# A change to a kernel

A Trainium2 kernel in Tile for eight cores. Each change is traced through the code before it is run; then its result is given, and at the end why.

## The inputs

From the reference program:

~~~python
kernel_name = 'mk_prb_d1_jaxref_r4_ecfbfb'
def setup_float32(seed: int=0):
    np.random.seed(seed)
    _w = jnp.asarray
    def _L0_attn_setup():
        import jax, jax.numpy as jnp
        import numpy as np
        DIM = 512
        HIDDEN = 704
        EPS = 1e-05
        key = jax.random.key(0)
        ks = jax.random.split(key, 8)
        B, T = (4, 512)
        x = jax.random.normal(ks[0], (B, T, DIM), dtype=jnp.float32)
        Wk = jax.random.normal(ks[1], (HIDDEN, DIM), dtype=jnp.float32) / np.sqrt(DIM)
        Wr = jax.random.normal(ks[2], (HIDDEN, DIM), dtype=jnp.float32) / np.sqrt(DIM)
        Wv = jax.random.normal(ks[3], (DIM, HIDDEN), dtype=jnp.float32) / np.sqrt(HIDDEN)
        time_mix_k = jnp.ones((DIM,), dtype=jnp.float32)
        time_mix_r = jnp.ones((DIM,), dtype=jnp.float32)
        time_decay = jax.random.uniform(ks[4], (HIDDEN,), dtype=jnp.float32, minval=-0.1, maxval=-0.01)
        ln_gamma = jnp.ones((DIM,), dtype=jnp.float32)
        ln_beta = jnp.zeros((DIM,), dtype=jnp.float32)
        return {'x': x, 'time_mix_k': time_mix_k, 'time_mix_r': time_mix_r, 'Wk': Wk, 'Wr': Wr, 'Wv': Wv, 'time_decay': time_decay, 'ln_gamma': ln_gamma, 'ln_beta': ln_beta}
    _L0_attn_in = _L0_attn_setup()
    def _L0_ffn_setup():
        import jax, jax.numpy as jnp
        import numpy as np
        key = jax.random.key(0)
        k1, k2, k3, k4, k5 = jax.random.split(key, 5)
        B, L, H, N = (2, 512, 512, 2048)
        x = jax.random.normal(k1, (B, L, H), dtype=jnp.float32)
        W0 = jax.random.normal(k2, (N, H), dtype=jnp.float32) * (1.0 / np.sqrt(H))
        bias0 = jax.random.normal(k3, (N,), dtype=jnp.float32) * 0.02
        W1 = jax.random.normal(k4, (H, N), dtype=jnp.float32) * (1.0 / np.sqrt(N))
        bias1 = jax.random.normal(k5, (H,), dtype=jnp.float32) * 0.02
        return {'x': x, 'W0': W0, 'bias0': bias0, 'W1': W1, 'bias1': bias1}
    _L0_ffn_in = _L0_ffn_setup()
    _d = {'L0_attn_x': _L0_attn_in['x'], 'L0_attn_time_mix_k': _L0_attn_in['time_mix_k'], 'L0_attn_time_mix_r': _L0_attn_in['time_mix_r'], 'L0_attn_Wk': _L0_attn_in['Wk'], 'L0_attn_Wr': _L0_attn_in['Wr'], 'L0_attn_Wv': _L0_attn_in['Wv'], 'L0_attn_time_decay': _L0_attn_in['time_decay'], 'L0_attn_ln_gamma': _L0_attn_in['ln_gamma'], 'L0_attn_ln_beta': _L0_attn_in['ln_beta'], 'L0_ffn_W0': _L0_ffn_in['W0'], 'L0_ffn_bias0': _L0_ffn_in['bias0'], 'L0_ffn_W1': _L0_ffn_in['W1'], 'L0_ffn_bias1': _L0_ffn_in['bias1']}
    _x0 = _d['L0_attn_x']
    _d['L0_attn_x'] = jax.random.normal(jax.random.fold_in(jax.random.key(0), 1), (4, 1024, 512), dtype=_x0.dtype)
    del _x0
    return _d
def setup_inputs():
    return {k: jnp.asarray(v).astype(jnp.bfloat16) for k, v in setup_float32(0).items()}
~~~

## The kernel

This version passes the check below.

~~~python
import math
from concourse import mybir
import concourse.bass as bass
from concourse.libnrt import (
    PhysicalAddress,
    get_dma_mask_from_physical,
    logical_to_physical_core_id,
)
F32 = mybir.dt.float32
BF = mybir.dt.bfloat16
AF = mybir.ActivationFunctionType
ALU = mybir.AluOpType
POOL = mybir.EngineType.Pool
SP = mybir.EngineType.SP
EPS = 1e-5
ARMS = 256
QUAD = ("core_b", "hbm")
def input_shard_spec():
    return {
        "L0_attn_x": (("core_a", "core_b"), "hbm", None),
        "L0_ffn_W0": (QUAD, None),
        "L0_ffn_bias0": (QUAD,),
        "L0_ffn_W1": (None, QUAD),
        "L0_attn_Wk": (None, QUAD),
        "L0_attn_Wr": (None, QUAD),
        "L0_attn_Wv": (QUAD, None),
    }
def route(arm, src_rank, dst_rank):
    base = arm.logical - arm.logical % 8
    dst = logical_to_physical_core_id(base + dst_rank, arm.node_id_4)
    src = logical_to_physical_core_id(base + src_rank, arm.node_id_4)
    pa = PhysicalAddress.from_phys(dst, node_id=arm.node_id_4)
    return dict(pid=pa.pnc, routing_id=pa.rid, dma_engine_mask=get_dma_mask_from_physical(src, dst))
def width(arm, src_rank, dst_rank):
    return bin(route(arm, src_rank, dst_rank)["dma_engine_mask"]).count("1")
def parts(arm, src_rank, dst_ranks, dsts, srcs, sems):
    ways = [route(arm, src_rank, d) for d in dst_ranks]
    mask = 0xFFFF
    for w in ways:
        mask &= w["dma_engine_mask"]
    bits = [b for b in range(16) if mask >> b & 1]
    n = len(ways)
    cut = [len(bits) * i // n for i in range(n + 1)]
    return [
        bass.RemoteDMATransfer(
            dma_engine_mask=sum(1 << b for b in bits[cut[i] : cut[i + 1]]),
            srcs=[srcs[i]],
            dsts=[bass.Dst(dsts[i], rid=w["routing_id"], pnc=w["pid"], write_sem=sems[i].sem)],
        )
        for i, w in enumerate(ways)
    ]
def kernel(tc, ins, outs):
    with tc.manual_schedule():
        body(tc, ins, outs)
def body(tc, ins, outs):
    nc = tc.nc
    out = outs[0]
    x = ins["L0_attn_x"]
    Wk, Wr, Wv = ins["L0_attn_Wk"], ins["L0_attn_Wr"], ins["L0_attn_Wv"]
    W0, W1 = ins["L0_ffn_W0"], ins["L0_ffn_W1"]
    o = out.rearrange("b t c -> (b t) c").rearrange("(r a p) c -> r p a c", r=8, p=128)
    G = [list(range(8))]
    HJ = [128] * 5 + [64]
    STORES = [(0, 0, 512, 2), (1, 0, 512, 2), (2, 0, 256, 1), (2, 256, 512, 1), (3, 0, 256, 1), (3, 256, 512, 2)]
    GRP = [[(0, 8)]] * 2 + [[(0, 4), (4, 8)]] * 3 + [[(0, 1), (1, 4), (4, 8)]]
    V, S_, T, P = nc.vector, nc.scalar, nc.tensor, nc.gpsimd
    with (
        tc.sbuf_pool(name="sb", bufs=1) as sb,
        tc.sbuf_pool(name="wk", bufs=4) as wk,
        tc.psum_pool(name="pm", bufs=5) as pm,
        tc.psum_pool(name="pt", bufs=3) as pt,
    ):
        def new(shape, dt, name):
            return sb.tile(shape, dt, name=name)
        xt = new([128, 4, 512], BF, "xt")
        prm, prb, b00 = new([32, 128], BF, "prm"), new([4, 128], BF, "prb"), new([128, 4], F32, "b00")
        w0s = new([128, 4, 512], BF, "w0s")
        wks, wrs = new([128, 6, 128], BF, "wks"), new([128, 6, 128], BF, "wrs")
        w1s, wvs = new([128, 4, 512], BF, "w1s"), new([128, 704], BF, "wvs")
        bc = new([128, 3, 512], BF, "bc")
        idn, warm = new([128, 128], BF, "idn"), new([128, 512], BF, "warm")
        nhalf, zst = new([128, 4], F32, "nhalf"), new([128, 4], F32, "zst")
        sout, sin = [new([128, 4], F32, f"sout{g}") for g in range(2)], [new([128, 4], F32, f"sin{g}") for g in range(2)]
        mv, rs, ve4 = new([128, 4, 2], F32, "mv"), new([128, 4], F32, "rs"), new([128, 4], F32, "ve4")
        xn = new([128, 4, 512], BF, "xn")
        pc, wd, ee = new([128, 32], F32, "pc"), new([128, 6], F32, "wd"), new([128, 6], F32, "ee")
        w0T = [new([128, 2052], BF, f"w0T{d}") for d in range(4)]
        w1T = [new([128, 2048], BF, f"w1T{d}") for d in range(4)]
        wkT, wrT, wvT = new([128, 2880], BF, "wkT"), new([128, 2880], BF, "wrT"), new([128, 3072], BF, "wvT")
        wko, wro, wvo = new([128, 704], BF, "wko"), new([128, 704], BF, "wro"), new([128, 768], BF, "wvo")
        xT, xs = new([128, 4, 512], BF, "xT"), new([128, 4, 512], BF, "xs")
        xk, xr = new([128, 4, 512], BF, "xk"), new([128, 4, 512], BF, "xr")
        edge, halo = new([128, 2, 4], BF, "edge"), new([128, 4], BF, "halo")
        land = new([128, 4, 8, 512], BF, "land")
        DT = new([128, 16, 512], BF, "DT")
        rk, S, rr, A = (new([128, 6, 512], BF, n) for n in ("rk", "S", "rr", "A"))
        bb, xb = new([128, 512], BF, "bb"), new([128, 4, 512], BF, "xb")
        xv = x[0].rearrange("(a p) c -> p a c", p=128)
        for a, q in ((0, nc.sync), (1, nc.scalar), (2, nc.sync)):
            q.dma_start(out=xt[:, a, :], in_=xv[:, a, :])
        nc.scalar.dma_start(out=w0s[:], in_=W0[:, :].rearrange("(a p) c -> p a c", p=128))
        nc.sync.dma_start(out=xt[:, 3, :], in_=xv[:, 3, :])
        V.memset(nhalf[:], -0.5)
        V.memset(warm[:], 0.0)
        tiny = wk.tile([128, 1], F32, name="tiny")
        S_.activation(tiny[:], nhalf[:, 0:1], AF.Gelu)
        P.memset(prm[:], 0.0)
        P.memset(idn[:], 0.0)
        P.affine_select(out=idn[:], in_=idn[:], pattern=[[-1, 128]], compare_op=ALU.not_equal, fill=1.0, base=0, channel_multiplier=1)
        td = ins["L0_attn_time_decay"]
        def load_kr(s, w):
            nc.sync.dma_start(out=s[:, 0:5, :], in_=w[0:640, :].rearrange("(a p) c -> p a c", p=128))
            nc.sync.dma_start(out=s[0:64, 5, :], in_=w[640:704, :])
        load_kr(wks, Wk)
        nc.sync.dma_start(out=prb[:], in_=ins["L0_ffn_bias0"][:].rearrange("(a p) -> a p", p=128))
        load_kr(wrs, Wr)
        nc.sync.dma_start(out=prm[0:4, :], in_=ins["L0_attn_time_mix_k"][:].rearrange("(a p) -> a p", p=128))
        nc.sync.dma_start(out=prm[4:8, :], in_=ins["L0_attn_time_mix_r"][:].rearrange("(a p) -> a p", p=128))
        nc.sync.dma_start(out=prm[8:13, :], in_=td[0:640].rearrange("(a p) -> a p", p=128))
        nc.sync.dma_start(out=prm[13:14, 0:64], in_=td[640:704].rearrange("(a p) -> a p", p=64))
        nc.sync.dma_start(out=wvs[:], in_=Wv[:, :])
        nc.sync.dma_start(out=w1s[:], in_=W1[:, :].rearrange("(a p) c -> p a c", p=128))
        for i, n in enumerate(("L0_attn_ln_gamma", "L0_attn_ln_beta", "L0_ffn_bias1")):
            nc.sync.dma_start(out=bc[:, i, :], in_=ins[n][:].rearrange("(o c) -> o c", o=1).to_broadcast([128, 512]))
        P.memset(zst[:], 0.0)
        for g in range(2):
            P.memset(sout[g][:], 0.0)
        P.memset(xs[:, :, 0:1], 0.0)
        P.memset(wvo[:, 640:768], 0.0)
        P.memset(A[:, 5, :], 0.0)
        P.memset(ee[:], math.e)
        pw = pm.tile([128, 512], F32, name="mm")
        for _ in range(8):
            T.matmul(pw[:], lhsT=warm[:, 0:128], rhs=warm[:], start=True, stop=True)
        shared = [halo[:], land[:], wkT[:], wrT[:], wvT[:]] + [t[:] for t in sin + w0T[1:] + w1T[1:]]
        with tc.collective(replica_groups=G, shared_outs=shared, sems=9 + sum(q[1] > 1 for g in GRP for q in g)) as cc_:
            s_k, s_st0, s_st1, s_r, s_v, s_w1, s_loc, s_w0, s_w023 = cc_.sems[0:9]
            s_state = [s_st0, s_st1]
            free = list(cc_.sems[9:])
            s_out = [[free.pop() if q[1] > 1 else None for q in g] for g in GRP]
            def quad(r, d):
                return r - r % 4 + (r + d) % 4
            def spread(arm, dst, src, sem):
                r = arm.logical % 8
                ds = (1, 2, 3, 0)
                n = src.shape[1]
                cc_.remote_dma_fused(parts(arm, r, [quad(r, d) for d in ds], [dst[:, r % 4 * n : r % 4 * n + n]] * 4, [src[:]] * 4, [sem] * 4), local_sem=s_loc)
            def rotate(arm, tiles, d, sem):
                r = arm.logical % 8
                cc_.remote_dma(tiles[d][:], tiles[0][:], remote_sem=sem, local_sem=s_loc, **route(arm, r, quad(r, d)))
            def stats(a):
                st = wk.tile([128, 6], F32, name="st")
                V.bn_stats(st[:], xt[:, a, :])
                V.bn_aggr(mv[:, a, :], st[:])
            def rstd(a0, a1):
                V.tensor_scalar(ve4[:, a0:a1], mv[:, a0:a1, 1], EPS, None, ALU.add)
                P.tensor_tensor(out=rs[:, a0:a1], in0=ve4[:, a0:a1], in1=nhalf[:, a0:a1], op=ALU.pow)
            def normalize(a):
                V.tensor_scalar(xn[:, a, :], xt[:, a, :], mv[:, a, 0:1], rs[:, a : a + 1], ALU.subtract, ALU.mult)
            stats(0)
            rstd(0, 1)
            stats(1)
            rstd(1, 2)
            normalize(0)
            stats(2)
            normalize(1)
            def w0_transposes(pp, c):
                for n in range(4):
                    T.transpose(pp[:, n * 128 : n * 128 + 128], w0s[:, n, c * 128 : c * 128 + 128], idn[:])
            def xn_transposes(pp, h, a):
                for c in range(4):
                    T.transpose(pp[:, c, a * 128 : a * 128 + 128], xn[:, 2 * h + a, c * 128 : c * 128 + 128], idn[:])
            def xT_copy(pp, h):
                V.tensor_copy(xT[:, :, h * 256 : h * 256 + 256], pp[:])
            def shift(h, pp):
                S_.copy(xs[:, :, h * 256 + 1 : h * 256 + 257 - h], pp[:, :, 0 : 256 - h])
            def kr_transposes(pp, s):
                for j, hj in enumerate(HJ):
                    T.transpose(pp[:, j * 128 : j * 128 + hj], s[0:hj, j, :], idn[0:hj, 0:hj])
            px0 = pm.tile([128, 4, 256], BF, name="mm")
            xn_transposes(px0, 0, 0)
            pp = pt.tile([128, 1024], BF, name="pt")
            for c in range(2):
                w0_transposes(pp[:, c * 512 : c * 512 + 512], c)
                S_.copy(w0T[0][:, c * 512 : c * 512 + 512], pp[:, c * 512 : c * 512 + 512])
            xn_transposes(px0, 0, 1)
            xT_copy(px0, 0)
            for c in (2, 3):
                pp = pt.tile([128, 512], BF, name="pt")
                w0_transposes(pp, c)
                (S_.copy if c == 2 else V.tensor_copy)(w0T[0][:, c * 512 : c * 512 + 512], pp[:])
            pp = pt.tile([128, 1024], BF, name="pt")
            kr_transposes(pp, wks)
            T.transpose(pp[:, 704:708], prb[0:4, :], idn[0:4, 0:4])
            S_.copy(w0T[0][:, 2048:2052], pp[:, 704:708])
            S_.copy(b00[:], pp[:, 704:708])
            shift(0, px0)
            stats(3)
            rstd(2, 4)
            V.tensor_copy(wko[:], pp[:, 0:704])
            normalize(2)
            normalize(3)
            def gelu(d, i, p, b0):
                S_.activation(DT[:, d * 4 + i, :], p[:], AF.Gelu, bias=b0[:, i : i + 1])
            def ffn1_mm(d, i, p, h0, h1):
                for c in range(4):
                    T.matmul(p[:, h0:h1], lhsT=w0T[d][:, c * 512 + i * 128 : c * 512 + i * 128 + 128], rhs=xT[:, c, h0:h1], start=c == 0, stop=c == 3)
            ps = [pm.tile([128, 512], F32, name="mm") for _ in range(4)]
            for i in range(4):
                ffn1_mm(0, i, ps[i], 0, 256)
            pp = pt.tile([128, 1024], BF, name="pt")
            kr_transposes(pp, wrs)
            S_.copy(wro[:], pp[:, 0:704])
            px1 = pm.tile([128, 4, 256], BF, name="mm")
            xn_transposes(px1, 1, 0)
            xn_transposes(px1, 1, 1)
            xT_copy(px1, 1)
            shift(1, px1)
            pp = pt.tile([128, 1024], BF, name="pt")
            T.transpose(pp[:, 0:32], prm[0:32, :], idn[0:32, 0:32])
            V.tensor_copy(edge[:, 1, :], xT[:, :, 1])
            V.tensor_copy(edge[:, 0, :], xT[:, :, 511])
            V.tensor_copy(pc[:], pp[:, 0:32])
            def w1_transposes(h):
                pp = pt.tile([128, 1024], BF, name="pt")
                for i in range(2):
                    for c in range(4):
                        n = 2 * h + i
                        T.transpose(pp[:, i * 512 + c * 128 : i * 512 + c * 128 + 128], w1s[:, c, n * 128 : n * 128 + 128], idn[:])
                return pp
            pv = pt.tile([128, 1024], BF, name="pt")
            for j, hj in enumerate(HJ):
                T.transpose(pv[0:hj, j * 128 : j * 128 + 128], wvs[:, j * 128 : j * 128 + hj], idn[:])
            p1 = w1_transposes(0)
            for i in range(4):
                ffn1_mm(0, i, ps[i], 256, 512)
                gelu(0, i, ps[i], b00)
            S_.copy(wvo[:, 0:640], pv[:, 0:640])
            S_.copy(wvo[0:64, 640:768], pv[0:64, 640:768])
            S_.copy(w1T[0][:, 0:1024], p1[:])
            for arm in tc.SwitchCoreId([POOL], n=ARMS):
                rotate(arm, w0T, 1, s_w0)
                spread(arm, wkT, wko, s_k)
            for arm in tc.SwitchCoreId([POOL], n=ARMS):
                r = arm.logical % 8
                if r % 2 == 0:
                    cc_.remote_dma_fused(parts(arm, r, [r + 1, r, r, r], [halo[:], halo[:], sin[0][:], sin[1][:]], [edge[:, 0, :], edge[:, 1, :], zst[:], zst[:]], [s_k, s_k, s_st0, s_st1]), local_sem=s_loc)
            cc_.wait_inc(s_w0, 16, acquire=[w0T[1][:]])
            cc_.wait_inc(s_k, 20, acquire=[wkT[:], halo[:]])
            P.tensor_tensor(out=wd[:], in0=ee[:], in1=pc[:, 8:14], op=ALU.pow)
            P.tensor_scalar(wd[:], wd[:], -1.0, None, ALU.mult)
            P.tensor_tensor(out=wd[:], in0=ee[:], in1=wd[:], op=ALU.pow)
            for arm in tc.SwitchCoreId([POOL], n=ARMS):
                spread(arm, wrT, wro, s_r)
                rotate(arm, w0T, 2, s_w023)
                rotate(arm, w0T, 3, s_w023)
                spread(arm, wvT, wvo, s_v)
            cc_.wait_inc(s_r, 16, acquire=[wrT[:]])
            cc_.wait_inc(s_w023, 32, acquire=[w0T[2][:], w0T[3][:]])
            def ffn1(d):
                b0 = wk.tile([128, 4], F32, name="b0")
                S_.copy(b0[:], w0T[d][:, 2048:2052])
                for i in range(4):
                    p = pm.tile([128, 512], F32, name="mm")
                    ffn1_mm(d, i, p, 0, 512)
                    gelu(d, i, p, b0)
            ffn1(1)
            p1 = w1_transposes(1)
            S_.copy(w1T[0][:, 1024:2048], p1[:])
            def mix(t, off):
                for c in range(4):
                    V.scalar_tensor_tensor(out=t[:, c, :], in0=xs[:, c, :], scalar=pc[:, off + c : off + c + 1], in1=xT[:, c, :], op0=ALU.mult, op1=ALU.add)
            d0 = wk.tile([128, 4], F32, name="d0")
            def fix(t, off):
                d1 = wk.tile([128, 4], F32, name="d1")
                V.tensor_tensor(out=d1[:], in0=d0[:], in1=pc[:, off : off + 4], op=ALU.mult)
                V.tensor_tensor(out=t[:, :, 0], in0=d1[:], in1=xT[:, :, 0], op=ALU.add)
            for h in range(2):
                hs = slice(h * 256, h * 256 + 256)
                V.tensor_tensor(out=xs[:, :, hs], in0=xs[:, :, hs], in1=xT[:, :, hs], op=ALU.subtract)
            mix(xk, 0)
            V.tensor_tensor(out=d0[:], in0=halo[:], in1=xT[:, :, 0], op=ALU.subtract)
            fix(xk, 0)
            mix(xr, 4)
            fix(xr, 4)
            def kr_mm(p, w, j, n, src, c):
                T.matmul(p, lhsT=w[:, c * 704 + j * 128 : c * 704 + j * 128 + n], rhs=src[:, c, :], start=c == 0, stop=c == 3)
            def project(w, src, fin):
                for j in range(5):
                    p = pm.tile([128, 512], F32, name="mm")
                    for c in range(4):
                        kr_mm(p[:], w, j, 128, src, c)
                    fin(j, p)
            project(wkT, xk, lambda j, p: S_.activation(rk[:, j, :], p[:], AF.Relu))
            p = pm.tile([128, 512], F32, name="mm")
            for c in range(4):
                kr_mm(p[0:64], wkT, 5, 64, xk, c)
                kr_mm(p[64:128], wrT, 5, 64, xr, c)
            S_.activation(rk[0:64, 5, :], p[0:64], AF.Relu)
            S_.copy(rr[0:64, 5, :], p[64:128])
            for g in range(2):
                cc_.wait_inc(s_state[g], 4, acquire=[sin[g][:]])
                for j in range(3 * g, 3 * g + 3):
                    hj = HJ[j]
                    V.tensor_tensor_scan(S[0:hj, j, :], wd[0:hj, j : j + 1].to_broadcast([hj, 512]), rk[0:hj, j, :], sin[g][0:hj, j - 3 * g : j - 3 * g + 1], ALU.mult, ALU.add)
                if g == 0:
                    V.tensor_copy(sout[g][:, 0:3], S[:, 0:3, 511])
                else:
                    V.tensor_copy(sout[g][:, 0:2], S[:, 3:5, 511])
                    V.tensor_copy(sout[g][0:64, 2:3], S[0:64, 5:6, 511])
                for arm in tc.SwitchCoreId([POOL], n=ARMS):
                    r = arm.logical % 8
                    if r % 2 == 0:
                        cc_.remote_dma_fused(parts(arm, r, [r + 1] * 4, [sin[g][:]] * 4, [sout[g][:]] * 4, [s_state[g]] * 4)[:1], local_sem=s_loc)
            for arm in tc.SwitchCoreId([POOL], n=ARMS):
                for d in range(1, 4):
                    rotate(arm, w1T, d, s_w1)
            project(wrT, xr, lambda j, p: S_.copy(rr[:, j, :], p[:]))
            for j, hj in enumerate(HJ):
                V.tensor_tensor(out=A[0:hj, j, :], in0=S[0:hj, j, :], in1=rr[0:hj, j, :], op=ALU.mult)
            P.tensor_tensor(out=bb[:], in0=bc[:, 1, :], in1=bc[:, 2, :], op=ALU.add)
            for a in range(4):
                P.tensor_tensor(out=xb[:, a, :], in0=xt[:, a, :], in1=bb[:], op=ALU.add)
            ffn1(2)
            ffn1(3)
            cc_.wait_inc(s_v, 16, acquire=[wvT[:]])
            cc_.wait_inc(s_w1, 48, acquire=[t[:] for t in w1T[1:]])
            wv4 = wvT[:].rearrange("p (a c) -> p a c", a=4)
            zs = {}
            def att(a):
                p = pt.tile([128, 4, 128], F32, name="pt")
                for j in range(6):
                    T.matmul(p[:], lhsT=A[:, j, a * 128 : a * 128 + 128], rhs=wv4[:, :, j * 128 : j * 128 + 128], start=j == 0, stop=j == 5)
                pf = p[:].rearrange("p a c -> p (a c)")
                st = wk.tile([128, 6], F32, name="st")
                m2 = wk.tile([128, 2], F32, name="m2")
                ve = wk.tile([128, 1], F32, name="ve")
                rs2 = wk.tile([128, 1], F32, name="rs2")
                V.bn_stats(st[:], pf)
                V.bn_aggr(m2[:], st[:])
                V.tensor_scalar(ve[:], m2[:, 1:2], EPS, None, ALU.add)
                P.tensor_tensor(out=rs2[:], in0=ve[:], in1=nhalf[:, 0:1], op=ALU.pow)
                def rest():
                    z = wk.tile([128, 512], BF, name="z")
                    V.tensor_scalar(z[:], pf, m2[:, 0:1], rs2[:], ALU.subtract, ALU.mult)
                    V.tensor_tensor(out=z[:], in0=z[:], in1=bc[:, 0, :], op=ALU.mult)
                    V.tensor_tensor(out=z[:], in0=z[:], in1=xb[:, a, :], op=ALU.add)
                    zs[a] = z
                return rest
            def ffn2(a, c0, c1):
                p = pm.tile([128, 512], F32, name="mm")
                for n in range(16):
                    T.matmul(p[:, 0 : c1 - c0], lhsT=DT[:, n, a * 128 : a * 128 + 128], rhs=w1T[n // 4][:, n % 4 * 512 + c0 : n % 4 * 512 + c1], start=n == 0, stop=n == 15)
                y = land[:, a, 0, c0:c1]
                V.tensor_tensor(out=y, in0=p[:, 0 : c1 - c0], in1=zs[a][:, c0:c1], op=ALU.add)
                return y
            def output(k, then=None):
                a, c0, c1, n = STORES[k]
                w = (c1 - c0) // n
                for i in range(n):
                    e0, e1 = c0 + i * w, c0 + i * w + w
                    y = ffn2(a, e0, e1)
                    if i == 0 and then:
                        then()
                    end = i == n - 1
                    for arm in tc.SwitchCoreId([POOL, SP] if end else [POOL], n=ARMS):
                        r = arm.logical % 8
                        if r:
                            sem = s_out[k][[q0 <= r < q1 for q0, q1 in GRP[k]].index(True)]
                            cc_.remote_dma(land[:, a, r, e0:e1], y, remote_sem=sem, local_sem=s_loc, **route(arm, r, 0))
                        elif end:
                            for g, (q0, q1) in enumerate(GRP[k]):
                                if q1 > 1:
                                    cc_.wait_inc(s_out[k][g], n * sum(width(arm, q, 0) for q in range(q0, q1) if q), acquire=[land[:, a, max(q0, 1) : q1, c0:c1]])
                                nc.sync.dma_start(out=o[q0:q1, :, a, c0:c1].rearrange("r p c -> p r c"), in_=land[:, a, q0:q1, c0:c1])
                        if end and k == len(STORES) - 1:
                            sent = sum(c[3] for c in STORES) * width(arm, r, 0) if r else 0
                            cc_.wait_inc(s_loc, (144 if r % 2 else 168) + sent, block_collective=True)
            rest = att(0)
            then = att(1)
            rest()
            for k in range(len(STORES)):
                output(k, then)
                then = att(k + 2) if k < 2 else None
~~~

## The check

Each version is built for the chip and then run in the instruction-level simulator with its race detector on. The run must end, and the outputs must be finite and agree with the reference within bounds. A version can fail by a data race, a semaphore race, a deadlock, NaN or inf, wrong values, a read of memory that it has not written, or a refusal by the build. The simulator fills memory that was never written with NaN and refuses most reads of bytes that still belong to an earlier tile. Tile gives a tile its slot at its first write; tiles of one tag take their slots in the order in which the code first writes them, while other ready work may be reordered; a deadlock over slots is found when the kernel is built.

## Change 1, to the kernel above

~~~diff
--- before.py
+++ after.py
@@ -96,10 +96,13 @@
         rk, S, rr, A = (new([128, 6, 512], BF, n) for n in ("rk", "S", "rr", "A"))
         bb, xb = new([128, 512], BF, "bb"), new([128, 4, 512], BF, "xb")
         xv = x[0].rearrange("(a p) c -> p a c", p=128)
-        for a, q in ((0, nc.sync), (1, nc.scalar), (2, nc.sync)):
-            q.dma_start(out=xt[:, a, :], in_=xv[:, a, :])
-        nc.scalar.dma_start(out=w0s[:], in_=W0[:, :].rearrange("(a p) c -> p a c", p=128))
-        nc.sync.dma_start(out=xt[:, 3, :], in_=xv[:, 3, :])
+        w0v = W0[:, :].rearrange("(a p) c -> p a c", p=128)
+        for a in range(2):
+            nc.sync.dma_start(out=xt[:, a, :], in_=xv[:, a, :])
+        for n in range(4):
+            nc.sync.dma_start(out=w0s[:, n, :], in_=w0v[:, n, :])
+        for a in range(2, 4):
+            nc.sync.dma_start(out=xt[:, a, :], in_=xv[:, a, :])
         V.memset(nhalf[:], -0.5)
         V.memset(warm[:], 0.0)
         tiny = wk.tile([128, 1], F32, name="tiny")
@@ -130,7 +133,7 @@
         P.memset(A[:, 5, :], 0.0)
         P.memset(ee[:], math.e)
         pw = pm.tile([128, 512], F32, name="mm")
-        for _ in range(8):
+        for _ in range(6):
             T.matmul(pw[:], lhsT=warm[:, 0:128], rhs=warm[:], start=True, stop=True)
         shared = [halo[:], land[:], wkT[:], wrT[:], wvT[:]] + [t[:] for t in sin + w0T[1:] + w1T[1:]]
         with tc.collective(replica_groups=G, shared_outs=shared, sems=9 + sum(q[1] > 1 for g in GRP for q in g)) as cc_:
@@ -153,51 +156,40 @@
                 V.bn_stats(st[:], xt[:, a, :])
                 V.bn_aggr(mv[:, a, :], st[:])
             def rstd(a0, a1):
-                V.tensor_scalar(ve4[:, a0:a1], mv[:, a0:a1, 1], EPS, None, ALU.add)
-                P.tensor_tensor(out=rs[:, a0:a1], in0=ve4[:, a0:a1], in1=nhalf[:, a0:a1], op=ALU.pow)
+                P.scalar_tensor_tensor(out=rs[:, a0:a1], in0=mv[:, a0:a1, 1], scalar=EPS, in1=nhalf[:, a0:a1], op0=ALU.add, op1=ALU.pow)
             def normalize(a):
                 V.tensor_scalar(xn[:, a, :], xt[:, a, :], mv[:, a, 0:1], rs[:, a : a + 1], ALU.subtract, ALU.mult)
+            def xn_transposes(pp, a):
+                for c in range(4):
+                    T.transpose(pp[:, c, :], xn[:, a, c * 128 : c * 128 + 128], idn[:])
+            def kr_transposes(pp, s):
+                for j, hj in enumerate(HJ):
+                    T.transpose(pp[:, j * 128 : j * 128 + hj], s[0:hj, j, :], idn[0:hj, 0:hj])
+            w0v = w0T[0][:, 0:2048].rearrange("p (c n k) -> p c n k", c=4, n=4)
+            def w0_chunk(n):
+                pp = pt.tile([128, 4, 128], BF, name="pt")
+                for c in range(4):
+                    T.transpose(pp[:, c, :], w0s[:, n, c * 128 : c * 128 + 128], idn[:])
+                S_.copy(w0v[:, :, n, :], pp[:])
             stats(0)
             rstd(0, 1)
             stats(1)
             rstd(1, 2)
-            normalize(0)
+            w0_chunk(0)
+            w0_chunk(1)
+            for a in range(2):
+                normalize(a)
+                pp = pm.tile([128, 4, 128], BF, name="mm")
+                xn_transposes(pp, a)
+                V.tensor_copy(xT[:, :, a * 128 : a * 128 + 128], pp[:])
+                w0_chunk(2 + a)
+            pp = pt.tile([128, 1024], BF, name="pt")
+            T.transpose(pp[:, 0:4], prb[0:4, :], idn[0:4, 0:4])
+            S_.copy(w0T[0][:, 2048:2052], pp[:, 0:4])
+            S_.copy(b00[:], pp[:, 0:4])
             stats(2)
-            normalize(1)
-            def w0_transposes(pp, c):
-                for n in range(4):
-                    T.transpose(pp[:, n * 128 : n * 128 + 128], w0s[:, n, c * 128 : c * 128 + 128], idn[:])
-            def xn_transposes(pp, h, a):
-                for c in range(4):
-                    T.transpose(pp[:, c, a * 128 : a * 128 + 128], xn[:, 2 * h + a, c * 128 : c * 128 + 128], idn[:])
-            def xT_copy(pp, h):
-                V.tensor_copy(xT[:, :, h * 256 : h * 256 + 256], pp[:])
-            def shift(h, pp):
-                S_.copy(xs[:, :, h * 256 + 1 : h * 256 + 257 - h], pp[:, :, 0 : 256 - h])
-            def kr_transposes(pp, s):
-                for j, hj in enumerate(HJ):
-                    T.transpose(pp[:, j * 128 : j * 128 + hj], s[0:hj, j, :], idn[0:hj, 0:hj])
-            px0 = pm.tile([128, 4, 256], BF, name="mm")
-            xn_transposes(px0, 0, 0)
-            pp = pt.tile([128, 1024], BF, name="pt")
-            for c in range(2):
-                w0_transposes(pp[:, c * 512 : c * 512 + 512], c)
-                S_.copy(w0T[0][:, c * 512 : c * 512 + 512], pp[:, c * 512 : c * 512 + 512])
-            xn_transposes(px0, 0, 1)
-            xT_copy(px0, 0)
-            for c in (2, 3):
-                pp = pt.tile([128, 512], BF, name="pt")
-                w0_transposes(pp, c)
-                (S_.copy if c == 2 else V.tensor_copy)(w0T[0][:, c * 512 : c * 512 + 512], pp[:])
-            pp = pt.tile([128, 1024], BF, name="pt")
-            kr_transposes(pp, wks)
-            T.transpose(pp[:, 704:708], prb[0:4, :], idn[0:4, 0:4])
-            S_.copy(w0T[0][:, 2048:2052], pp[:, 704:708])
-            S_.copy(b00[:], pp[:, 704:708])
-            shift(0, px0)
             stats(3)
             rstd(2, 4)
-            V.tensor_copy(wko[:], pp[:, 0:704])
             normalize(2)
             normalize(3)
             def gelu(d, i, p, b0):
@@ -209,13 +201,15 @@
             for i in range(4):
                 ffn1_mm(0, i, ps[i], 0, 256)
             pp = pt.tile([128, 1024], BF, name="pt")
+            kr_transposes(pp, wks)
+            V.tensor_copy(wko[:], pp[:, 0:704])
+            pp = pt.tile([128, 1024], BF, name="pt")
             kr_transposes(pp, wrs)
             S_.copy(wro[:], pp[:, 0:704])
             px1 = pm.tile([128, 4, 256], BF, name="mm")
-            xn_transposes(px1, 1, 0)
-            xn_transposes(px1, 1, 1)
-            xT_copy(px1, 1)
-            shift(1, px1)
+            xn_transposes(px1[:, :, 0:128], 2)
+            xn_transposes(px1[:, :, 128:256], 3)
+            V.tensor_copy(xT[:, :, 256:512], px1[:])
             pp = pt.tile([128, 1024], BF, name="pt")
             T.transpose(pp[:, 0:32], prm[0:32, :], idn[0:32, 0:32])
             V.tensor_copy(edge[:, 1, :], xT[:, :, 1])
@@ -276,8 +270,8 @@
                 V.tensor_tensor(out=d1[:], in0=d0[:], in1=pc[:, off : off + 4], op=ALU.mult)
                 V.tensor_tensor(out=t[:, :, 0], in0=d1[:], in1=xT[:, :, 0], op=ALU.add)
             for h in range(2):
-                hs = slice(h * 256, h * 256 + 256)
-                V.tensor_tensor(out=xs[:, :, hs], in0=xs[:, :, hs], in1=xT[:, :, hs], op=ALU.subtract)
+                l, u = max(h * 256, 1), h * 256 + 256
+                V.tensor_tensor(out=xs[:, :, l:u], in0=xT[:, :, l - 1 : u - 1], in1=xT[:, :, l:u], op=ALU.subtract)
             mix(xk, 0)
             V.tensor_tensor(out=d0[:], in0=halo[:], in1=xT[:, :, 0], op=ALU.subtract)
             fix(xk, 0)
~~~

### Trace

**Step 1. The diff in order.**
- Loads: `w0s` now arrives in four `[128, 512]` slices, `xt` in four, all on `nc.sync`. `w0v` names the DRAM view.
- Warm-up: 6 matmuls into `pw` instead of 8.
- `rstd`: one `P.scalar_tensor_tensor` replaces a Vector add and a Pool pow. `ve4` loses its accesses.
- New `xn_transposes(pp, a)`; `kr_transposes` moved; `w0v` rebound to a 4-D view of `w0T[0][:, 0:2048]`; `w0_chunk(n)` on tag `pt`.
- Front section: `px0` goes, two `[128, 4, 128]` tiles on tag `mm` replace it; bias columns go to a `pt` tile of their own at columns 0:4.
- `wks` transposes and the `wko` copy move after the first half of FFN1. `px1` is filled through slices.
- `shift` is removed; `xs` is computed directly from two slices of `xT`.

**Step 2. Loads.** `w0s[:, n, :]` from `w0v[:, n, :]` for n = 0..3 covers all 4 × 512 columns. `xt` slices 0, 1, then 2, 3 cover all four. Is completion order assumed anywhere? The Trainium skill's DMA page says DMAs through one issuer are not ordered in completion, but each reader here (`V.bn_stats` on `xt[:, a, :]`, `T.transpose` on `w0s[:, n, ...]`) is a tracked dependency on its own DMA, for which Tile generates the semaphore. No slice overlaps another.

**Step 3. The rebinding of `w0v`.** Do the four DMAs or `w0_chunk` see the wrong object? The DMAs are traced before the line `w0v = w0T[0][:, 0:2048].rearrange(...)`; `w0_chunk` is first called after it and looks the name up then. Each user gets the intended view.

**Step 4. Layout of `w0T[0]`.** The view index (c, n, k) is column c·512 + n·128 + k.
- n = 0: `pp[:, c, :]` is the transpose of `w0s[:, 0, c*128:...]`, stored at c·512 + 0..127.
- n = 2: c = 1 goes to 768..895.
- n = 3: c = 3 goes to 1920..2047.

`ffn1_mm` reads `c * 512 + i * 128`, which is chunk n = i. The old code put block n at n·128 inside chunk c, the same place. All 2048 columns are written, and 2048:2052 comes from `S_.copy(w0T[0][:, 2048:2052], pp[:, 0:4])`. So the 2052 columns sent by `rotate` are complete.

**Step 5. `rstd` on Pool.** The result is (mv + EPS) pow −0.5, the same formula. Operands: `mv[:, a0:a1, 1]` has shape [128, n] with step 2, `nhalf[:, a0:a1]` is [128, n], `rs` matches; all F32 in SBUF, starting at partition 0. No PSUM operand, so the GpSimd ban on PSUM is not touched. Does Pool accept this two-operator form? The Trainium skill does not say. The kernel already uses the form on Vector and `ALU.pow` in a Pool `tensor_tensor`; the combination is the newest instruction in the change. `mv` is written by Vector and `nhalf` by a Vector memset, both cross-engine edges that Tile tracks. `normalize(a)` reads `rs[:, a:a+1]`: calls (0,1), (1,2), (2,4) write columns 0, 1, 2–3 before their readers. The printed lines show no illegal operand.

**Step 6. `ve4` without a writer.** Does anything still read it? Its only users were the two replaced lines; `att` has its own `ve`. An unread, unwritten tile feeds nothing.

**Step 7. Tag `mm`, 5 slots.** First writes: `pw` slot 0; front tiles 1 and 2; `ps[0..3]` on 3, 4, 0, 1; `px1` on 2.
- `ps[2]` needs `pw` released: its six matmuls lie earlier on TensorE.
- `ps[3]` needs the a = 0 tile released by its `V.tensor_copy` into `xT`.
- `px1` needs the a = 1 tile's copy.

Both copies come before anything on Vector that waits for `ps` or `px1`. A front tile is 4·128·2 = 1024 B and `px1` is 4·256·2 = 2048 B, each within one bank. Is there a cycle at FFN1? Half 0 reads `xT[:, c, 0:256]`, written by those two copies, and needs nothing from `px1`. Half 1 comes after the `px1` copy. The next `mm` tile, in `ffn1(1)`, follows the gelus.

**Step 8. Tag `pt`, 3 slots.** Order: chunks 0–3 on slots 0, 1, 2, 0; bias 1; `wks` 2; `wrs` 0; `prm` 1; `pv` 2; `p1` 0.
- Chunk 3 waits for the ScalarE copy of chunk 0.
- `wrs` waits for chunk 3's copy.
- `pv` waits for `V.tensor_copy(wko[:], pp[:, 0:704])`.

That Vector copy stands after `normalize(3)`, which needs only `xt`, `mv` and `rs`; it then waits for the `wks` transposes. They follow half 0 of FFN1, whose inputs are already copied. The Vector copy of `px1` follows it, and TensorE produces `px1` after `wrs` without waiting for that copy. No loop closes.

**Step 9. PSUM contents read.** `wks`: j = 0..4 fill 0:640, j = 5 fills 640:704, and the copy reads 0:704. Bias: 0:4 written, 0:4 read. Front tiles: c = 0..3 fill all 512. `px1`: a = 2 fills `[:, :, 0:128]`, a = 3 fills `[:, :, 128:256]`. Does a 2-byte transpose go astray in the strided slices? The PSUM page says pairs of slots are written as a word and land correctly with unit step, even length and 4-byte starts; each transpose here writes a unit-step run of 128, or 4 and 64, at an even column. It also clears the bank's bits, but nothing accumulates in these tiles.

**Step 10. `xT` and `edge`.** a = 0, 1 write columns 0:128 and 128:256; `px1` writes 256:512. `edge` reads columns 1 and 511 after that in Vector program order, with tracked dependencies.

**Step 11. `xs`.** h = 0: l = 1, u = 256, output 1:256 from `xT[0:255] − xT[1:256]`. h = 1: 256:512 from `xT[255:511] − xT[256:512]`. Column 0 keeps `P.memset(xs[:, :, 0:1], 0.0)`; formerly it held −`xT[0]`. Does that change the result? `mix` gives a finite column 0, and `fix(xk, 0)` and `fix(xr, 4)` overwrite `t[:, :, 0]` from `d0`. The old operands were bf16 copies of the same transposed values, so the other columns agree.

**Step 12. Removed waits and counts.** The removed ScalarE shifts were the only other writers of `xs`. No `remote_dma`, `wait_inc` or `s_loc` constant changes; the sent tiles `wko`, `w0T[0]`, `edge` keep local writers before the Pool sends. Six warm matmuls still write a tile nobody reads.

**Step 13. Weighing.** No fault was found in values, slots, coverage or ordering. The riskiest new access is the Pool `scalar_tensor_tensor` with `pow`; its operands are plain SBUF F32 of equal shape, and `rs` is complete before each `normalize`. The column-0 change of `xs` is closed by `fix`. The forecast is that the version passes.

Verdict before the run: it passes the check (chance of passing: 87 in 100).

### Result

The version was refused by the build.

~~~text
ValueError: I-212: Engine Pool is invalid for TensorScalarPtr instruction. Must be DVE. A scalar_tensor_tensor runs only on the Vector engine (DVE), and the compiler refuses the program. Use nc.vector.scalar_tensor_tensor
~~~

## Trying a fix

The message says that a scalar_tensor_tensor, which the build names TensorScalarPtr, was put on Pool, while only the Vector engine runs it. The change set this off in `rstd`, where `P.scalar_tensor_tensor(out=rs[:, a0:a1], ...)` fuses the add of `EPS` and the pow; Step 5 raised the question and let it pass. The only other scalar_tensor_tensor, in `mix`, is already on `V`. A repair has to supply (variance + EPS) pow -0.5 without that instruction. A single Vector instruction would rest on a pow that the kernel never runs on Vector. Two Pool instructions keep the work off Vector, as the change intended: `P.tensor_scalar` with one immediate, as used on `wd`, into `ve4`, then the former `P.tensor_tensor` pow.

~~~diff
--- before.py
+++ after.py
@@ -157,5 +157,6 @@
                 V.bn_aggr(mv[:, a, :], st[:])
             def rstd(a0, a1):
-                P.scalar_tensor_tensor(out=rs[:, a0:a1], in0=mv[:, a0:a1, 1], scalar=EPS, in1=nhalf[:, a0:a1], op0=ALU.add, op1=ALU.pow)
+                P.tensor_scalar(ve4[:, a0:a1], mv[:, a0:a1, 1], EPS, None, ALU.add)
+                P.tensor_tensor(out=rs[:, a0:a1], in0=ve4[:, a0:a1], in1=nhalf[:, a0:a1], op=ALU.pow)
             def normalize(a):
                 V.tensor_scalar(xn[:, a, :], xt[:, a, :], mv[:, a, 0:1], rs[:, a : a + 1], ALU.subtract, ALU.mult)
~~~

Both Pool forms already occur in the passing kernel, and the refused instruction is gone. `ve4` is still allocated and its columns are written before the pow reads them; Tile tracks that edge, and both instructions cover the same partitions. The new details are an add in a Pool `tensor_scalar` and its step-2 input from `mv`. The refusal may have hidden a fault in the reordered front section, but the slot orders and written columns close there, so a pass is likely. Chance of passing: 88 in 100.

The patched version passed the check.

The pass confirms that the build takes the add and the pow as two Pool instructions and that the rest of change 1 meets the check; the patched version was not run on a chip. The patch cures the fault for the check. It gives up the single fused instruction and keeps `ve4`, but leaves the work off Vector. The add could also sit on Vector, as `att` does with `ve`.

## Why change 1 failed

The rule that decides the case comes from the build's message: a `scalar_tensor_tensor` is taken on Vector only, whatever its operands. Before the change `rstd` used a `V.tensor_scalar` and a `P.tensor_tensor`, and the kernel's one `scalar_tensor_tensor`, in `mix`, stood on `V`. Shapes, dtypes and memory play no part in the refusal.

On a chip. The build refuses this version, so no program exists and nothing reaches a chip.

The trace in hindsight. Step 5 went wrong. It asked "Does Pool accept this two-operator form?" and closed on "The printed lines show no illegal operand". It checked operands and memory, while the open question was about the engine. The neighbours that it cited were other instructions: `ALU.pow` in a Pool `tensor_tensor` shows that Pool takes the operator, and `mix` shows the fused form on `V` only.

The printed kernel gave a hint. It issues `tensor_tensor` and `tensor_scalar` on `P`, but its one `scalar_tensor_tensor` on `V`, and it spent a Vector add and the buffer `ve4` ahead of a Pool pow. That suggests the limit but does not prove it. Step 13 named the right instruction as the riskiest access, then closed it with operand shapes again.

The patched version keeps every other line of the change and passed, in agreement with steps 2 to 4 and 7 to 12. It gives `ve4` its writer and reader back, so its run does not test step 6.

To carry over. When a change fuses two instructions and issues the result on another engine, check that this engine accepts that instruction, apart from whether its operands and its operator are legal there; on Pool, `scalar_tensor_tensor` is refused by the build.
